# Reworked final phase of the MoE block: expert-pair sum, two layer norms, residual add and output store, done over three token sets spread across VectorE, ScalarE and GpSimd

A Trainium2 kernel in raw Bass, reviewed for correctness before it was run.

## The reference

~~~python
import numpy as np
import jax
import jax.numpy as jnp
def _softmax(x, axis=-1):
    return jax.nn.softmax(x, axis=axis)
def _gelu(x):
    return jax.nn.gelu(x, approximate=True)
def _silu(x):
    return jax.nn.silu(x)
def _sigmoid(x):
    return jax.nn.sigmoid(x)
def _layernorm(x, axis=-1, eps=1e-05):
    m = jnp.mean(x, axis=axis, keepdims=True)
    v = jnp.var(x, axis=axis, keepdims=True)
    return (x - m) / jnp.sqrt(v + eps)
def _scatter_add(tgt, idx, src, axis=0):
    return tgt.at[idx].add(src)
def _segment_sum(src, seg, n):
    return jax.ops.segment_sum(src, seg, n)
kernel_name = 'mk_seq_postln_d1_jaxref_r8_83b021'
def setup_inputs(seed: int=0):
    np.random.seed(seed)
    _w = jnp.asarray
    def _L0_attn_setup():
        import jax, jax.numpy as jnp
        import numpy as np
        B, S, D = (4, 256, 128)
        def _xavier(key, shape):
            bound = float(np.sqrt(6.0 / (shape[0] + shape[1])))
            return jax.random.uniform(key, shape, dtype=jnp.float32, minval=-bound, maxval=bound)
        key = jax.random.key(seed)
        k0, k1, k2, k3 = jax.random.split(key, 4)
        return {'embeddings': jax.random.normal(k0, (B, S, D), dtype=jnp.float32), 'W_Q': _xavier(k1, (D, D)), 'W_K': _xavier(k2, (D, D)), 'W_V': _xavier(k3, (D, D))}
    _L0_attn_in = _L0_attn_setup()
    def _L0_ffn_setup():
        import jax, jax.numpy as jnp
        import numpy as np
        TOP_K = 2
        TEMP = 0.9
        EPS = 1e-05
        B, S, D, F, E = (2, 256, 128, 512, 8)
        def _moe_forward(x, gate_w, gate_b, w1, b1, w2, b2, ln_g, ln_b):
            logits = (x @ gate_w + gate_b) / TEMP
            topk_vals, topk_idx = jax.lax.top_k(logits, TOP_K)
            keep = jax.nn.one_hot(topk_idx, E, dtype=jnp.bool_).any(-2)
            masked = jnp.where(keep, logits, -jnp.inf)
            gate_probs = jax.nn.softmax(masked, axis=-1)
            h = jnp.einsum('bsd,edf->bsef', x, w1) + b1
            h = jax.nn.gelu(h, approximate=False)
            expert_out = jnp.einsum('bsef,efd->bsed', h, w2) + b2
            out = jnp.einsum('bse,bsed->bsd', gate_probs, expert_out)
            mu = out.mean(-1, keepdims=True)
            var = out.var(-1, keepdims=True)
            out = (out - mu) / jnp.sqrt(var + EPS) * ln_g + ln_b
            return out
        key = jax.random.key(seed)
        ks = jax.random.split(key, 4)
        scale_in = 1.0 / np.sqrt(D)
        scale_ff = 1.0 / np.sqrt(F)
        return {'x': jax.random.normal(ks[0], (B, S, D), jnp.float32), 'gate_w': jax.random.normal(ks[1], (D, E), jnp.float32) * scale_in, 'gate_b': jnp.zeros((E,), jnp.float32), 'w1': jax.random.normal(ks[2], (E, D, F), jnp.float32) * scale_in, 'b1': jnp.zeros((E, F), jnp.float32), 'w2': jax.random.normal(ks[3], (E, F, D), jnp.float32) * scale_ff, 'b2': jnp.zeros((E, D), jnp.float32), 'ln_g': jnp.ones((D,), jnp.float32), 'ln_b': jnp.zeros((D,), jnp.float32)}
    _L0_ffn_in = _L0_ffn_setup()
    _d = {'L0_attn_embeddings': _L0_attn_in['embeddings'], 'L0_attn_W_Q': _L0_attn_in['W_Q'], 'L0_attn_W_K': _L0_attn_in['W_K'], 'L0_attn_W_V': _L0_attn_in['W_V'], 'L0_ffn_gate_w': _L0_ffn_in['gate_w'], 'L0_ffn_gate_b': _L0_ffn_in['gate_b'], 'L0_ffn_w1': _L0_ffn_in['w1'], 'L0_ffn_b1': _L0_ffn_in['b1'], 'L0_ffn_w2': _L0_ffn_in['w2'], 'L0_ffn_b2': _L0_ffn_in['b2'], 'L0_ffn_ln_g': _L0_ffn_in['ln_g'], 'L0_ffn_ln_b': _L0_ffn_in['ln_b']}
    _x0 = _d['L0_attn_embeddings']
    _d['L0_attn_embeddings'] = jax.random.normal(jax.random.fold_in(jax.random.key(seed), 1), (8, 512, 128), dtype=_x0.dtype)
    del _x0
    return _d
def reference(L0_attn_embeddings, L0_attn_W_Q, L0_attn_W_K, L0_attn_W_V, L0_ffn_gate_w, L0_ffn_gate_b, L0_ffn_w1, L0_ffn_b1, L0_ffn_w2, L0_ffn_b2, L0_ffn_ln_g, L0_ffn_ln_b):
    def _L0_attn_ref(embeddings, W_Q, W_K, W_V):
        import jax, jax.numpy as jnp
        import numpy as np
        B, S, D = (4, 256, 128)
        def _xavier(key, shape):
            bound = float(np.sqrt(6.0 / (shape[0] + shape[1])))
            return jax.random.uniform(key, shape, dtype=jnp.float32, minval=-bound, maxval=bound)
        _, seq_len, d = embeddings.shape
        Q = embeddings @ W_Q
        K = embeddings @ W_K
        V = embeddings @ W_V
        scale = 1.0 / jnp.sqrt(jnp.float32(d))
        scores = jnp.einsum('bqd,bkd->bqk', Q, K) * scale
        causal = jnp.tril(jnp.ones((seq_len, seq_len), dtype=bool))
        scores = jnp.where(causal[None, :, :], scores, -jnp.inf)
        probs = jax.nn.softmax(scores, axis=-1)
        return jnp.einsum('bqk,bkd->bqd', probs, V)
    def _L0_ffn_ref(x, gate_w, gate_b, w1, b1, w2, b2, ln_g, ln_b):
        import jax, jax.numpy as jnp
        import numpy as np
        TOP_K = 2
        TEMP = 0.9
        EPS = 1e-05
        B, S, D, F, E = (2, 256, 128, 512, 8)
        def _moe_forward(x, gate_w, gate_b, w1, b1, w2, b2, ln_g, ln_b):
            logits = (x @ gate_w + gate_b) / TEMP
            topk_vals, topk_idx = jax.lax.top_k(logits, TOP_K)
            keep = jax.nn.one_hot(topk_idx, E, dtype=jnp.bool_).any(-2)
            masked = jnp.where(keep, logits, -jnp.inf)
            gate_probs = jax.nn.softmax(masked, axis=-1)
            h = jnp.einsum('bsd,edf->bsef', x, w1) + b1
            h = jax.nn.gelu(h, approximate=False)
            expert_out = jnp.einsum('bsef,efd->bsed', h, w2) + b2
            out = jnp.einsum('bse,bsed->bsd', gate_probs, expert_out)
            mu = out.mean(-1, keepdims=True)
            var = out.var(-1, keepdims=True)
            out = (out - mu) / jnp.sqrt(var + EPS) * ln_g + ln_b
            return out
        return _moe_forward(x, gate_w, gate_b, w1, b1, w2, b2, ln_g, ln_b)
    x = L0_attn_embeddings
    x = _layernorm(x + _L0_attn_ref(x, L0_attn_W_Q, L0_attn_W_K, L0_attn_W_V), axis=-1)
    x = _layernorm(x + _L0_ffn_ref(x, L0_ffn_gate_w, L0_ffn_gate_b, L0_ffn_w1, L0_ffn_b1, L0_ffn_w2, L0_ffn_b2, L0_ffn_ln_g, L0_ffn_ln_b), axis=-1)
    return x
_drawn_inputs = setup_inputs
def setup_inputs(seed=0):
    import zlib
    import numpy as np
    out = dict(_drawn_inputs(seed))
    spreads = {'L0_ffn_gate_b': (0.0, 0.1),
     'L0_ffn_b1': (0.0, 0.1),
     'L0_ffn_b2': (0.0, 0.1),
     'L0_ffn_ln_g': (1.0, 0.2),
     'L0_ffn_ln_b': (0.0, 0.1)}
    factors = {}
    for name, (base, spread) in spreads.items():
        noise = np.random.default_rng([zlib.crc32(name.encode()), seed]).standard_normal(out[name].shape)
        drawn = base * np.exp(spread * noise) if base else spread * noise
        out[name] = jnp.asarray(drawn.astype(out[name].dtype))
    for name, factor in factors.items():
        out[name] = (out[name] * factor).astype(out[name].dtype)
    return out
~~~

## The kernel before

This version passed the check below.

Parts that the change does not touch are left out, as marked.

~~~python
from contextlib import ExitStack
import concourse.bass as bass
from concourse import mybir
F32 = mybir.dt.float32
F16 = mybir.dt.float16
BF16 = mybir.dt.bfloat16
I32 = mybir.dt.int32
U32 = mybir.dt.uint32
U8 = mybir.dt.uint8
ALU = mybir.AluOpType
ACT = mybir.ActivationFunctionType
AX = mybir.AxisListType
P = 128
GROUPS = (3, 5)
UNROLL = 8
LAG = 2
TEMPERATURE = 0.9
EPS = 1e-5
WSCALE = 64.0
MASKED = -1e30
RSQRT_MAGIC = float(0x5F3759DF)
def moe_block(nc, emb, W_Q, W_K, W_V, gate_w, gate_b, w1, b1, w2, b2, ln_g, ln_b, out):
    B, S, D = emb.shape
    E, _, F = w1.shape
    TB = S // P
    NT = B * TB
    N = NT * P
    FC = F // P
    TOPK = 2
    SCALE = float(D) ** -0.5
# ... lines 31 to 37 left out
    J = sum(group_tiles)
    PREFILL = J // B
    assert J % B == 0
    ROW = D + 2
    GATE, BACK = D, D + 1
    slots = nc.dram_tensor("slots", [J * P, ROW], F32, kind="Internal").ap()
    returned = nc.dram_tensor("returned", [TOPK * N + J * P, D], F32, kind="Internal").ap()
    ctx = ExitStack()
    with ctx:
        def sb(name, shape, dt=F32):
            return ctx.enter_context(nc.sbuf_tensor(name, shape, dt))
        def sem(name):
            return ctx.enter_context(nc.semaphore(name))
# ... lines 51 to 68 left out
        OFF = [P * i * (i + 1) // 2 for i in range(TB + 1)]
# ... lines 70 to 80 left out
        xnT = sb("xnT", [P, S])
        x1 = sb("x1", [P, NT, D])
        gw = sb("gw", [P, E])
        gb = sb("gb", [P, E])
        lng = sb("lng", [P, D])
        lnb = sb("lnb", [P, D])
        logits = sb("logits", [P, TB, E])
        top = sb("top", [P, TB, E])
        topi = sb("topi", [P, TB, E], U32)
        gap = sb("gap", [P, NT])
        egap = sb("egap", [P, NT])
        p1 = sb("p1", [P, NT])
        chosen = sb("chosen", [P, TOPK, NT, E], F16)
        NG = max(GROUPS) * TB * TOPK
        total = sb("total", [P, NG, E])
# ... lines 96 to 101 left out
        slot_f = sb("slot_f", [P, NG])
        slot_of = sb("slot_of", [P, len(GROUPS), NG], U32)
        HB = 4
        passed = sb("passed", [1, max(group_tiles), E])
        passed_n = sb("passed_n", [1, max(group_tiles)])
        expert_of = sb("expert_of", [1, LAG + J + 2], I32)
        rows = sb("rows", [P, TOPK, NT, ROW])
        W = 2 * F
        wf = sb("wf", [P, W])
        PART = 2 * W + P
        experts = sb("experts", [P, E * PART], F16)
        BW, LO = F + D, 32
        bias_f = sb("bias_f", [LO + E, BW])
        bias_t = sb("bias_t", [LO + E, BW], F16)
        bias = sb("bias", [P, BW], F16)
        y_low = sb("y_low", [P, HB, D])
        slot_x = sb("slot_x", [P, HB, D])
        slot_meta = sb("slot_meta", [P, J, 2])
        slot_xT = sb("slot_xT", [P, 2, 2 * P], F16)
        h = sb("h", [P, 2, F])
        hh, hl = sb("hh", [P, HB, F], F16), sb("hl", [P, HB, F], F16)
        y = sb("y", [P, J, ROW])
        ya, yb = x_in, x_res
        stats2 = sb("stats2", [P, TB, 6])
        moments2 = sb("moments2", [P, TB, 2])
        rstd2 = sb("rstd2", [P, TB])
        res = probs[:, 0:2 * S].rearrange("p (i t d) -> p i t d", i=2, t=TB)
        bank = [ctx.enter_context(nc.psum_tensor(f"bank{i}", [P, 512], F32)) for i in range(8)]
        A0, A1, S01, S2, S3, T0, T1, O = bank
        score = [S01[:, 0:P], S01[:, P:3 * P], S2[:, 0:3 * P], S3[:, 0:4 * P]]
        route = T1
        psT, psH, psY = (A0, A1), (S2, S3), (T0, T1, O, S01)
        const_ready = sem("const_ready")
        ones_ready = sem("ones_ready")
        w_loaded = sem("w_loaded")
        small_loaded = sem("small_loaded")
        x_in_loaded = sem("x_in_loaded")
        x_res_loaded = sem("x_res_loaded")
        ew_loaded = sem("ew_loaded")
        prefilled = sem("prefilled")
        wT_psum, wT_ready = sem("wT_psum"), sem("wT_ready")
        m_psum, m_ready = sem("m_psum"), sem("m_ready")
        xT_psum, xT_ready = sem("xT_psum"), sem("xT_ready")
        g_psum, g_ready = sem("g_psum"), sem("g_ready")
        v_psum, v_ready = sem("v_psum"), sem("v_ready")
        scores_psum, negmax_ready = sem("scores_psum"), sem("negmax_ready")
        probs_ready = sem("probs_ready")
        pT_psum, pT_act, pT_dve = sem("pT_psum"), sem("pT_act"), sem("pT_dve")
        attn_psum, attn_read = sem("attn_psum"), sem("attn_read")
        dve_step = sem("dve_step")
        xn_ready, xnT_psum, xnT_ready = sem("xn_ready"), sem("xnT_psum"), sem("xnT_ready")
        halves_ready, x1_kept = sem("halves_ready"), sem("x1_kept")
        x1b_ready = sem("x1b_ready")
        rows_copied = [sem(f"rows_copied{g}") for g in range(len(GROUPS))]
        logits_psum, logits_read = sem("logits_psum"), sem("logits_read")
        chosen_ready = sem("chosen_ready")
        route_psum, route_read = sem("route_psum"), sem("route_read")
        egap_ready = sem("egap_ready")
        dispatch_ready = sem("dispatch_ready")
        dispatched = [sem(f"dispatched{g}") for g in range(len(GROUPS))]
        ws_ready = sem("ws_ready")
        wh_ready, wl_ready = sem("wh_ready"), sem("wl_ready")
        bias_loaded, bias_ready = sem("bias_loaded"), sem("bias_ready")
        slot_loaded = [sem(f"slot_loaded{s}") for s in range(HB)]
        meta_loaded = sem("meta_loaded")
        wait_held = sem("wait_held")
        slotT_psum, slotT_ready = sem("slotT_psum"), sem("slotT_ready")
        h_psum, gelu_ready, h_split = sem("h_psum"), sem("gelu_ready"), sem("h_split")
        hh_ready = sem("hh_ready")
        y_psum, y_low_ready, y_ready = sem("y_psum"), sem("y_low_ready"), sem("y_ready")
        y_returned = [sem(f"y_returned{g}") for g in range(len(GROUPS))]
        pair_loaded, pair_used = sem("pair_loaded"), sem("pair_used")
        res_ready, stored = sem("res_ready"), [sem(f"stored{i}") for i in range(2)]
        NCONST = 14
        UNITS = 3
        UNIT = [(0, 1), (2,), (3,)]
        block = ctx.enter_context(nc.Block())
        emb_t = emb.rearrange("b (t p) d -> b p t d", p=P)
        out_t = out.rearrange("b (t p) d -> b p t d", p=P)
        def chunks(e, low):
            return experts[:, bass.ds(e * PART, 2 * W)].rearrange("p (c k d) -> p c k d", k=2, d=P)[:, :, low, :]
        @block.sync
        def _(sp):
            def batch(x, b):
                return x[b] if isinstance(b, int) else x[bass.ds(b, 1)].rearrange("a p t d -> (a p) t d")
            def copies(b, group):
                tiles = bass.ds(b * TB, TB)
                sp.wait_ge(xn_ready, b + 1)
                sp.dma_start(x1[:, tiles, :], xn[:]).then_inc(x1_kept, 16)
                sp.wait_ge(halves_ready, b + 1)
                sp.dma_start(rows[:, 1, tiles, 0:D], rows[:, 0, tiles, 0:D]).then_inc(rows_copied[group], 16)
            def load_x_in(b):
                sp.wait_ge(xT_psum, b)
                sp.dma_start(x_in[:], batch(emb_t, b)).then_inc(x_in_loaded, 16)
            def load_x_res(b):
                sp.wait_ge(attn_read, b)
                sp.dma_start(x_res[:], batch(emb_t, b)).then_inc(x_res_loaded, 16)
            def beside_step(b, group):
                load_x_in(b + 2)
                copies(b - 1, group)
                load_x_res(b + 1)
            sp.dma_start(x_in[:], emb_t[0]).then_inc(x_in_loaded, 16)
            sp.dma_start(wq[:], W_Q).then_inc(w_loaded, 16)
            sp.dma_start(wk[:], W_K).then_inc(w_loaded, 16)
            sp.dma_start(wv[:], W_V).then_inc(w_loaded, 16)
            sp.dma_start(x_res[:], emb_t[0]).then_inc(x_res_loaded, 16)
            sp.dma_start(gw[:], gate_w).then_inc(small_loaded, 16)
            for row, src, n in ((gb, gate_b, E), (lng, ln_g, D), (lnb, ln_b, D)):
                sp.dma_start(row[:], src.rearrange("(a e) -> a e", a=1).broadcast_to([P, n])).then_inc(small_loaded, 16)
            for r in (0, LO):
                sp.dma_start(bias_f[r:r + E, 0:F], b1).then_inc(bias_loaded, 16)
# ... lines 213 to 215 left out
            load_x_res(1)
            with sp.Fori(1, GROUPS[0] + 1) as b:
                beside_step(b, 0)
            with sp.Fori(GROUPS[0] + 1, B - 2) as b:
                beside_step(b, 1)
            copies(B - 3, 1)
            load_x_res(B - 1)
            copies(B - 2, 1)
            copies(B - 1, 1)
            for g in range(len(GROUPS)):
                sp.wait_ge(dispatched[g], 16 * TOPK * GROUPS[g] * TB)
                i0, i1 = group_first[g] // UNROLL, (group_first[g] + group_tiles[g]) // UNROLL
                def slot_loads(i, first=False):
                    if not first:
                        sp.wait_ge(meta_loaded, 16 * i)
                    sp.dma_start(slot_meta[:, bass.ds(i * UNROLL, UNROLL), :],
                                 slots[bass.ds(i * (UNROLL * P), UNROLL * P), GATE:ROW]
                                 .rearrange("(j p) w -> p j w", p=P)).then_inc(meta_loaded, 16)
                    first_slot = i * (UNROLL * P) if first else sp.snap(i * (UNROLL * P))
                    for s in range(UNROLL):
                        if not first:
                            sp.wait_ge(slotT_psum, i * UNROLL + (s - HB + 1))
                            sp.sem_inc(wait_held, 1)
                        elif s >= HB:
                            sp.wait_ge(slotT_psum, s - HB + 1)
                        sp.dma_start(slot_x[:, s % HB, :], slots[bass.ds(first_slot + s * P, P), 0:D]).then_inc(slot_loaded[s % HB], 16)
                if i0 == 0:
                    slot_loads(0, first=True)
                    i0 = 1
                with sp.Fori(i0, i1) as i:
                    slot_loads(i)
            for g in range(len(GROUPS)):
                sp.wait_ge(y_returned[g], 16 * group_tiles[g])
                for b in range(group_b0[g], group_b0[g] + GROUPS[g]):
                    if b:
                        sp.wait_ge(pair_used, b)
                    for k, buf in ((0, ya), (1, yb)):
                        r0 = k * N + b * S
                        sp.dma_start(buf[:], returned[r0:r0 + S, :].rearrange("(t p) d -> p t d", p=P)).then_inc(pair_loaded, 16)
            for i in range(2):
                sp.wait_ge(stored[i], 16 * (B // 2))
        @block.tensor
        def _(pe):
            def transpose_x(b):
                pe.wait_ge(x_in_loaded, (b + 1) * 16)
                if not isinstance(b, int) or b:
                    pe.wait_ge(v_ready, b)
                for t in range(TB):
                    m = nc.tensor.transpose(A0[:, t * P:(t + 1) * P], x_in[:, t, :], ident[:])
                m.then_inc(xT_psum, 1)
            def project_g(b):
                pe.wait_ge(xT_ready, b + 1)
                nc.tensor.matmul(A0[:], mqk[:], xT[:], start=True, stop=True).then_inc(g_psum, 1)
            def project_v(b):
                pe.wait_ge(g_ready, b + 1)
                for t in range(TB):
                    m = nc.tensor.matmul(A0[:, t * P:(t + 1) * P], xT[:, t * P:(t + 1) * P], wv[:], start=True, stop=True)
                m.then_inc(v_psum, 1)
            def scores(b):
                pe.wait_ge(g_ready, b + 1)
                if not isinstance(b, int) or b:
                    pe.wait_ge(probs_ready, b * UNITS)
# ... lines 278 to 282 left out
            def transpose_probs(b, u):
# ... lines 284 to 293 left out
                for i in UNIT[u]:
                    for j in range(i + 1):
                        o = OFF[i] + j * P
                        m = nc.tensor.transpose(bk[:, o - o0:o - o0 + P], probs[:, o:o + P], ident[:])
                m.then_inc(pT_psum, 1)
            def weigh_values(b, u):
                if u == 1:
                    pe.wait_ge(pT_dve, b + 1)
                else:
                    pe.wait_ge(pT_act, b * 2 + (1 if u == 0 else 2))
                if u == 0:
                    pe.wait_ge(v_ready, b + 1)
# ... lines 306 to 346 left out
            def prefix_sums(g):
# ... lines 348 to 358 left out
                nc.tensor.matmul(halves[0][:, 0:w].rearrange("p (k c) -> p k c", k=TOPK), before[:], picked, start=True, stop=True)
                nc.tensor.matmul(halves[1][:, 0:w].rearrange("p (k c) -> p k c", k=TOPK), ones_h[:], picked, start=True, stop=True).then_inc(route_psum, 1)
            pe.wait_ge(const_ready, NCONST)
            pe.wait_ge(w_loaded, 48)
# ... lines 363 to 372 left out
            ROUTE_AT = group_b0[1] + 2
# ... lines 374 to 445 left out
        def _(act):
            def copy_g(b):
                act.wait_ge(g_psum, b + 1)
                nc.scalar.activation(gT[:], A0[:], ACT.Copy).then_inc(g_ready, 1)
            def copy_v(b):
                act.wait_ge(v_psum, b + 1)
                nc.scalar.activation(v[:].rearrange("p t d -> p (t d)"), A0[:], ACT.Copy).then_inc(v_ready, 1)
            def copy_xnT(b):
                act.wait_ge(xnT_psum, b + 1)
                nc.scalar.activation(xnT[:], A1[:], ACT.Copy).then_inc(xnT_ready, 1)
            def copy_probsT(b, u):
                act.wait_ge(pT_psum, b * UNITS + (u + 1))
                a, n = OFF[UNIT[u][0]], OFF[UNIT[u][-1] + 1] - OFF[UNIT[u][0]]
                nc.scalar.activation(probsT[:, a:a + n], T0[:, 0:n], ACT.Copy).then_inc(pT_act, 1)
            def exponentials(b):
                for u in range(UNITS):
                    act.wait_ge(negmax_ready, b * UNITS + (u + 1))
                    for i in UNIT[u]:
                        col = bass.ds(b * TB + i, 1)
# ... lines 465 to 467 left out
            def copy_xT(b):
                act.wait_ge(xT_psum, b + 1)
                nc.scalar.activation(xT[:], A0[:], ACT.Copy).then_inc(xT_ready, 1)
            def load_expert(e):
                if not isinstance(e, int) or e:
                    act.wait_ge(wl_ready, e)
                act.dma_start(wf[:, 0:F], w1[bass.ds(e, 1)].rearrange("a p f -> (a p) f")).then_inc(ew_loaded, 16)
                act.dma_start(wf[:, F:W].rearrange("p (c d) -> p c d", c=FC),
                             w2[bass.ds(e, 1)].rearrange("a (c p) d -> p (a c) d", p=P)).then_inc(ew_loaded, 16)
# ... lines 477 to 479 left out
            def weights_high(e):
                act.wait_ge(ws_ready, e + 1)
                nc.scalar.activation(chunks(e, 0), wf[:].rearrange("p (c d) -> p c d", d=P), ACT.Copy).then_inc(wh_ready, 1)
            def step(b, first=False, last=False):
# ... lines 484 to 498 left out
            def gate_exp(g):
                t0, n = group_b0[g] * TB, GROUPS[g] * TB
                act.wait_ge(chosen_ready, group_b0[g] + GROUPS[g])
                nc.scalar.activation(egap[:, t0:t0 + n], gap[:, t0:t0 + n], ACT.Exp,
                                     scale=1.0 / TEMPERATURE).then_inc(egap_ready, 1)
            load_expert(0)
            act.wait_ge(const_ready, NCONST)
            act.wait_ge(wT_psum, 1)
            nc.scalar.activation(wqkT[:], A1[:, 0:2 * P], ACT.Copy).then_inc(wT_ready, 1)
            act.wait_ge(m_psum, 1)
            nc.scalar.activation(mqk[:], A1[:, 2 * P:3 * P], ACT.Copy, scale=SCALE).then_inc(m_ready, 1)
            copy_xT(0)
            copy_g(0)
# ... lines 512 to 514 left out
            ROUTE_AT = group_b0[1] + 2
            with act.Fori(1, ROUTE_AT) as b:
                step(b)
            gate_exp(0)
            with act.Fori(ROUTE_AT, B - 1) as b:
                step(b)
            step(B - 1, last=True)
            copy_xnT(B - 1)
            gate_exp(1)
            def copy_slots(j, s):
                act.wait_ge(slotT_psum, j + 1)
                nc.scalar.activation(slot_xT[:, s % 2, :], psT[s % 2][:, 0:P].bitcast(F16), ACT.Copy).then_inc(slotT_ready, 1)
            def gelu(j, s):
                act.wait_ge(h_psum, j + 1)
                nc.scalar.activation(h[:, s % 2, :], psH[s % 2][:], ACT.Gelu, scale=1.0 / WSCALE).then_inc(gelu_ready, 1)
            def weigh_low(j, s):
                nc.scalar.activation(y_low[:, s % HB, :], psY[s % HB][:, D:2 * D], ACT.Copy,
                                     scale=slot_meta[:, bass.ds(j, 1), 0:1].rearrange("p a d -> p (a d)")).then_inc(y_low_ready, 1)
            def body(i, last=False):
                act.wait_ge(meta_loaded, (i + 1) * 16)
                for s in range(UNROLL):
                    if s < UNROLL - 1 or not last:
                        copy_slots(i * UNROLL + (s + 1), s + 1)
                    gelu(i * UNROLL + s, s)
                    if not isinstance(i, int) or i or s >= LAG:
                        weigh_low(i * UNROLL + (s - LAG), (s - LAG) % UNROLL)
            copy_slots(0, 0)
            body(0)
            with act.Fori(1, J // UNROLL - 1) as i:
                body(i)
            body(J // UNROLL - 1, last=True)
            for s in range(LAG):
                act.wait_ge(y_psum, J - LAG + s + 1)
                weigh_low(J - LAG + s, (J - LAG + s) % UNROLL)
            for b in range(B):
                act.wait_ge(res_ready, b + 1)
                act.dma_start(out_t[b], res[:, b % 2]).then_inc(stored[b % 2], 16)
        @block.vector
        def _(dve):
            chain = [0]
            def link(ins):
                chain[0] += 1
                ins.then_inc(dve_step, 1)
                dve.wait_ge(dve_step, chain[0])
            def maxima(b):
                for u in range(UNITS):
                    dve.wait_ge(scores_psum, b * UNITS + (u + 1))
                    for i in UNIT[u]:
                        m = nc.vector.reduce_max(negmax[:, bass.ds(b * TB + i, 1)], score[i], AX.X, negate=True)
                    m.then_inc(negmax_ready, 1)
            def copy_probsT(b):
                dve.wait_ge(pT_psum, b * UNITS + 2)
                a, n = OFF[2], OFF[3] - OFF[2]
                nc.vector.tensor_copy(probsT[:, a:a + n], T1[:, 0:n]).then_inc(pT_dve, 1)
            def residual(b):
                dve.wait_ge(attn_psum, b + 1)
                nc.vector.reciprocal(rinv[:], rowsum[:, bass.ds(b * TB, TB)])
                dve.drain()
                dve.wait_ge(x_res_loaded, (b + 1) * 16)
                for t in range(TB):
                    m = nc.vector.scalar_tensor_tensor(out=z[:, t, :], in0=O[:, t * P:(t + 1) * P], scalar=rinv[:, t:t + 1],
                                                       in1=x_res[:, t, :], op0=ALU.mult, op1=ALU.add)
                m.then_inc(attn_read, 1)
            def rsqrt_step(i, r, variance, tmp):
                v = nc.vector
                if i == 0:
                    v.tensor_scalar(r.bitcast(I32), variance.bitcast(I32), -0.5, RSQRT_MAGIC, ALU.mult, ALU.add)
                elif i in (1, 5):
                    v.tensor_tensor(tmp, r, r, ALU.mult)
                elif i == 2:
                    v.tensor_tensor(tmp, tmp, variance, ALU.mult)
                elif i == 3:
                    v.scalar_tensor_tensor(out=tmp, in0=tmp, scalar=-10.0 / 3.0, in1=tmp, op0=ALU.add, op1=ALU.mult)
                elif i == 4:
                    v.scalar_tensor_tensor(out=r, in0=tmp, scalar=5.0, in1=r, op0=ALU.add, op1=ALU.mult)
                elif i == 6:
                    v.scalar_tensor_tensor(out=tmp, in0=tmp, scalar=-0.5 * 0.375 ** 3, in1=variance, op0=ALU.mult, op1=ALU.mult)
                else:
                    v.scalar_tensor_tensor(out=r, in0=tmp, scalar=1.5 * 0.375, in1=r, op0=ALU.add, op1=ALU.mult)
            def norm_and_choose(b, norm=True, choose=True):
                v = nc.vector
# ... lines 596 to 601 left out
                if choose:
                    dve.wait_ge(logits_psum, b)
                    v.tensor_tensor(logits[:], A1[:, 0:TB * E].rearrange("p (t e) -> p t e", t=TB),
                                    gb[:].rearrange("p (a e) -> p a e", a=1).broadcast_to([P, TB, E]), ALU.add).then_inc(logits_read, 1)
                dve.drain()
                if norm:
# ... lines 608 to 628 left out
                if norm:
# ... lines 630 to 643 left out
                    dve.drain()
                    v.tensor_tensor(halves[:, 0, tiles, D:2 * D], xn[:], halves[:, 0, tiles, 0:D], ALU.subtract).then_inc(halves_ready, 1)
            def step(b, first=False, last=False):
                copy_probsT(b)
# ... lines 648 to 651 left out
            def split_biases():
                dve.wait_ge(bias_loaded, 64)
                v, low = nc.vector, slice(LO, LO + E)
                v.tensor_scalar(bias_f[low, :], bias_f[low, :], WSCALE, None, ALU.mult).then_inc(bias_ready, 1)
                v.tensor_scalar(bias[0:E, :], bias_f[0:E, :], WSCALE, None, ALU.mult).then_inc(bias_ready, 1)
                dve.wait_ge(bias_ready, 2)
                v.tensor_copy(bias_t[low, :], bias_f[low, :]).then_inc(bias_ready, 1)
                dve.wait_ge(bias_ready, 3)
                v.tensor_tensor(bias[low, :], bias_f[low, :], bias_t[low, :], ALU.subtract).then_inc(bias_ready, 2)
            def assign(g):
                t0, n = group_b0[g] * TB, GROUPS[g] * TB
# ... lines 663 to 696 left out
                link(nc.vector.tensor_scalar(p1[:, t0:t0 + n], egap[:, t0:t0 + n], WSCALE, WSCALE, ALU.mult, ALU.add))
                link(nc.vector.reciprocal(p1[:, t0:t0 + n], p1[:, t0:t0 + n]))
                col = lambda k: rows[:, k, t0:t0 + n, GATE]
                nc.vector.tensor_copy(col(0), p1[:, t0:t0 + n])
                link(nc.vector.tensor_tensor(col(1), p1[:, t0:t0 + n], egap[:, t0:t0 + n], ALU.mult))
                nc.vector.memset(rinv[0:1, 0:1], 0.0).then_inc(dispatch_ready, 1)
            nc.vector.memset(ones[:], 1.0).then_inc(ones_ready, 1)
# ... lines 704 to 707 left out
            ROUTE_AT = group_b0[1] + 2
# ... lines 709 to 718 left out
            def split(i, s):
                dve.wait_ge(gelu_ready, i * UNROLL + (s + 1))
                nc.vector.tensor_copy(hh[:, s % HB, :], h[:, s % 2, :])
                dve.drain()
                nc.vector.tensor_tensor(hl[:, s % HB, :], h[:, s % 2, :], hh[:, s % HB, :], ALU.subtract).then_inc(h_split, 1)
            def weigh(j, s):
                tile = bass.ds(j, 1)
                flat = "p a d -> p (a d)"
                dve.wait_ge(y_low_ready, j + 1)
                nc.vector.scalar_tensor_tensor(out=y[:, tile, 0:D].rearrange(flat), in0=psY[s % HB][:, 0:D],
                                               scalar=slot_meta[:, tile, 0:1].rearrange(flat), in1=y_low[:, s % HB, :],
                                               op0=ALU.mult, op1=ALU.add).then_inc(y_ready, 1)
            def body(i):
                dve.wait_ge(meta_loaded, (i + 1) * 16)
                for s in range(UNROLL):
                    split(i, s)
                    if not isinstance(i, int) or i or s >= LAG:
                        weigh(i * UNROLL + (s - LAG), (s - LAG) % UNROLL)
            body(0)
            with dve.Fori(1, J // UNROLL) as i:
                body(i)
            for s in range(LAG):
                weigh(J - LAG + s, (J - LAG + s) % UNROLL)
            def norm_stats(src, st, mo, rs):
                for t in range(TB):
                    m = nc.vector.bn_stats(st[:, t, :], src[:, t, :])
                dve.drain()
                for t in range(TB):
                    m = nc.vector.bn_aggr(mo[:, t, :], st[:, t, :])
                dve.drain()
                nc.vector.tensor_scalar(var[:].rearrange("p (t a) -> p t a", a=1), mo[:, :, 1:2], EPS, None, ALU.add)
                for i in range(8):
                    dve.drain()
                    rsqrt_step(i, rs[:], var[:], square[:])
                dve.drain()
            for b in range(B):
                if b:
                    dve.wait_ge(res_ready, b)
                dve.wait_ge(pair_loaded, 32 * (b + 1))
                link(nc.vector.tensor_tensor(z[:], ya[:], yb[:], ALU.add))
                norm_stats(z, stats, moments, rstd)
                for t in range(TB):
                    ins = nc.vector.tensor_scalar(z[:, t, :], z[:, t, :], moments[:, t, 0:1], rstd[:, t:t + 1],
                                                  ALU.subtract, ALU.mult)
                link(ins)
                link(nc.vector.tensor_tensor(z[:], z[:], lng[:].rearrange("p (a d) -> p a d", a=1).broadcast_to([P, TB, D]), ALU.mult))
                if b == 0:
                    dve.wait_ge(x1b_ready, 1)
                nc.vector.tensor_tensor(z[:], z[:], x1[:, b * TB:(b + 1) * TB, :], ALU.add).then_inc(pair_used, 1)
                dve.wait_ge(pair_used, b + 1)
                norm_stats(z, stats2, moments2, rstd2)
                if b >= 2:
                    dve.wait_ge(stored[b % 2], 16 * (b // 2))
                for t in range(TB):
                    ins = nc.vector.tensor_scalar(res[:, b % 2, t, :], z[:, t, :], moments2[:, t, 0:1], rstd2[:, t:t + 1],
                                                  ALU.subtract, ALU.mult)
                ins.then_inc(res_ready, 1)
        @block.gpsimd
        def _(pool):
            made = sem("made")
            g = nc.gpsimd
            g.memset(ident[:], 0.0).then_inc(made, 1)
            g.memset(wscale[:], WSCALE).then_inc(const_ready, 1)
            g.memset(mask[:], 0.0).then_inc(made, 1)
            g.memset(before[:], 1.0).then_inc(made, 1)
            g.memset(ones_h[:], 1.0).then_inc(const_ready, 1)
            pool.wait_ge(made, 3)
            g.affine_select(out=ident[:], in_=ident[:], compare_op=ALU.not_equal, fill=1.0, base=0,
                            pattern=[[-1, P]], channel_multiplier=1).then_inc(const_ready, 1)
            g.affine_select(out=mask[:], in_=mask[:], compare_op=ALU.is_ge, fill=MASKED, base=0,
                            pattern=[[-1, P]], channel_multiplier=1).then_inc(const_ready, 1)
            g.affine_select(out=before[:], in_=before[:], compare_op=ALU.is_gt, fill=0.0, base=0,
                            pattern=[[1, P]], channel_multiplier=-1).then_inc(const_ready, 1)
            pool.wait_ge(const_ready, 5)
            g.tensor_copy(ident_h[:], ident[:]).then_inc(const_ready, 1)
            g.tensor_copy(ident_b[:], ident[:]).then_inc(const_ready, 1)
            g.iota(expert_id[:], [[1, E]], base=0, channel_multiplier=0, allow_small_or_imprecise_dtypes=True).then_inc(const_ready, 1)
            g.iota(tile_start[:], [[P, max(group_tiles)]], base=0, channel_multiplier=0,
                   allow_small_or_imprecise_dtypes=True).then_inc(const_ready, 1)
            g.iota(rows[:, :, :, BACK].bitcast(I32), [[N, TOPK], [P, NT]], base=0, channel_multiplier=1).then_inc(const_ready, 1)
            g.memset(y[:], 0.0).then_inc(made, 1)
            pool.wait_ge(made, 4)
            g.iota(y[:, :, BACK].bitcast(I32), [[P, J]], base=TOPK * N, channel_multiplier=1).then_inc(const_ready, 1)
            g.memset(expert_of[:], 0).then_inc(const_ready, 1)
            g.memset(bias[:], 0.0).then_inc(const_ready, 1)
            by_expert = experts[:].rearrange("p (e m) -> p e m", e=E)[:, :, 2 * W:PART]
            g.memset(by_expert, 0.0).then_inc(made, 1)
            pool.wait_ge(made, 5)
            g.affine_select(out=by_expert, in_=by_expert, compare_op=ALU.not_equal, fill=1.0, base=0,
                            pattern=[[-1, E], [0, P]], channel_multiplier=1).then_inc(made, 1)
            pool.wait_ge(made, 6)
            g.affine_select(out=by_expert, in_=by_expert, compare_op=ALU.not_equal, fill=1.0, base=-LO,
                            pattern=[[-1, E], [0, P]], channel_multiplier=1).then_inc(const_ready, 1)
            def split_weights(e):
                pool.wait_ge(ew_loaded, e * 32 + 32)
                g.tensor_tensor(wf[:], wf[:], wscale[:].broadcast_to([P, W]), ALU.mult).then_inc(ws_ready, 1)
                pool.wait_ge(wh_ready, e + 1)
                g.tensor_tensor(chunks(e, 1), wf[:].rearrange("p (c d) -> p c d", d=P), chunks(e, 0), ALU.subtract).then_inc(wl_ready, 1)
            def dispatch(gr, t0, t1):
                n = GROUPS[gr] * TB
                for t in range(t0, t1):
                    for k in range(TOPK):
                        c = k * n + t
                        g.indirect_dma_start(slots, bass.IndirectOffsetOnAxis(ap=slot_of[:, gr, c:c + 1], axis=0),
                                             rows[:, k, group_b0[gr] * TB + t, :], None).then_inc(dispatched[gr], 16)
            split_first = group_b0[1] + 2
            with pool.Fori(0, split_first) as e:
                split_weights(e)
            parts = E - split_first
            for i in range(parts):
                split_weights(split_first + i)
                if i == 0:
                    pool.wait_ge(dispatch_ready, 1)
                    pool.wait_ge(prefilled, 16 * -(-group_tiles[0] // PREFILL))
                    pool.wait_ge(rows_copied[0], 16 * GROUPS[0])
                n = GROUPS[0] * TB
                dispatch(0, n * i // parts, n * (i + 1) // parts)
            pool.wait_ge(dispatch_ready, 2)
            pool.wait_ge(prefilled, 16 * B)
            pool.wait_ge(rows_copied[1], 16 * GROUPS[1])
            dispatch(1, 0, GROUPS[1] * TB)
            pool.wait_ge(x1_kept, 16 * B)
            for b in range(B):
                tiles = slice(b * TB, (b + 1) * TB)
                ins = g.tensor_tensor(x1[:, tiles, :], x1[:, tiles, :], lnb[:].rearrange("p (a d) -> p a d", a=1).broadcast_to([P, TB, D]),
                                      ALU.add)
            ins.then_inc(x1b_ready, 1)
            for gr in range(len(GROUPS)):
                for j in range(group_first[gr], group_first[gr] + group_tiles[gr]):
                    pool.wait_ge(y_ready, j + 1)
                    g.indirect_dma_start(returned, bass.IndirectOffsetOnAxis(ap=slot_meta[:, j, 1:2].bitcast(U32), axis=0),
                                         y[:, j, 0:D], None).then_inc(y_returned[gr], 16)
_INS = ["L0_attn_embeddings", "L0_attn_W_Q", "L0_attn_W_K", "L0_attn_W_V", "L0_ffn_gate_w", "L0_ffn_gate_b",
        "L0_ffn_w1", "L0_ffn_b1", "L0_ffn_w2", "L0_ffn_b2", "L0_ffn_ln_g", "L0_ffn_ln_b"]
def kernel(**inputs):
    import numpy as _np
    import concourse.bacc as _bacc
    from concourse import mybir as _mybir
    from concourse.bass_utils import run_bass_kernel_spmd as _run
    nc = _bacc.Bacc("TRN2", target_bir_lowering=False, num_devices=1)
    arrays, args = {}, []
    for name in _INS:
        a = _np.ascontiguousarray(inputs[name])
        arrays[f"in_{name}_dram"] = a
        args.append(nc.dram_tensor(f"in_{name}_dram", a.shape, _mybir.dt.from_np(a.dtype), kind="ExternalInput").ap())
    shape = arrays["in_L0_attn_embeddings_dram"].shape
    args.append(nc.dram_tensor("out_0_dram", shape, _mybir.dt.float32, kind="ExternalOutput").ap())
    moe_block(nc, *args)
    r = _run(nc, [arrays], core_ids=[0])
    return r.results[0]["out_0_dram"]
~~~

## The change

The tail of the kernel, which ran batch by batch almost wholly on VectorE, now runs over three large token sets. The returned expert rows are loaded into the spent `rows` buffer through the `pair` views. VectorE adds the two rows and computes the moments, ScalarE applies each normalisation as `scale * x + bias`, and GpSimd multiplies by `lng` and adds the residual `x1`. Each set is handed on in two halves, so that the engines and the output stores overlap.

~~~diff
--- before.py
+++ after.py
@@ -120,13 +120,15 @@
         slot_xT = sb("slot_xT", [P, 2, 2 * P], F16)
         h = sb("h", [P, 2, F])
         hh, hl = sb("hh", [P, HB, F], F16), sb("hl", [P, HB, F], F16)
         y = sb("y", [P, J, ROW])
-        ya, yb = x_in, x_res
-        stats2 = sb("stats2", [P, TB, 6])
-        moments2 = sb("moments2", [P, TB, 2])
-        rstd2 = sb("rstd2", [P, TB])
-        res = probs[:, 0:2 * S].rearrange("p (i t d) -> p i t d", i=2, t=TB)
+        mid = (group_b0[1] * TB + NT) // 2
+        SETS = [(0, group_b0[1] * TB, 0), (group_b0[1] * TB, mid, 1), (mid, NT, 1)]
+        pair = [rows[:, k, :, 0:D] for k in range(TOPK)]
+        sum_stats = sb("sum_stats", [P, NT, 6])
+        sum_moments = sb("sum_moments", [P, NT, 2])
+        sum_var, sum_tmp = sb("sum_var", [P, NT]), sb("sum_tmp", [P, NT])
+        sum_rstd, sum_shift = sb("sum_rstd", [P, NT]), sb("sum_shift", [P, NT])
         bank = [ctx.enter_context(nc.psum_tensor(f"bank{i}", [P, 512], F32)) for i in range(8)]
         A0, A1, S01, S2, S3, T0, T1, O = bank
         score = [S01[:, 0:P], S01[:, P:3 * P], S2[:, 0:3 * P], S3[:, 0:4 * P]]
         route = T1
@@ -169,10 +171,12 @@
         h_psum, gelu_ready, h_split = sem("h_psum"), sem("gelu_ready"), sem("h_split")
         hh_ready = sem("hh_ready")
         y_psum, y_low_ready, y_ready = sem("y_psum"), sem("y_low_ready"), sem("y_ready")
         y_returned = [sem(f"y_returned{g}") for g in range(len(GROUPS))]
-        pair_loaded, pair_used = sem("pair_loaded"), sem("pair_used")
-        res_ready, stored = sem("res_ready"), [sem(f"stored{i}") for i in range(2)]
+        pair_loaded = [sem(f"pair_loaded{i}") for i in range(len(SETS))]
+        moments_ready, normed = sem("moments_ready"), sem("normed")
+        scaled, summed = sem("scaled"), sem("summed")
+        res_ready, stored = sem("res_ready"), sem("stored")
         NCONST = 14
         UNITS = 3
         UNIT = [(0, 1), (2,), (3,)]
         block = ctx.enter_context(nc.Block())
@@ -243,18 +247,21 @@
                     slot_loads(0, first=True)
                     i0 = 1
                 with sp.Fori(i0, i1) as i:
                     slot_loads(i)
-            for g in range(len(GROUPS)):
+            for i, (t0, t1, g) in enumerate(SETS):
                 sp.wait_ge(y_returned[g], 16 * group_tiles[g])
-                for b in range(group_b0[g], group_b0[g] + GROUPS[g]):
-                    if b:
-                        sp.wait_ge(pair_used, b)
-                    for k, buf in ((0, ya), (1, yb)):
-                        r0 = k * N + b * S
-                        sp.dma_start(buf[:], returned[r0:r0 + S, :].rearrange("(t p) d -> p t d", p=P)).then_inc(pair_loaded, 16)
-            for i in range(2):
-                sp.wait_ge(stored[i], 16 * (B // 2))
+                for k in range(TOPK):
+                    r0 = k * N
+                    sp.dma_start(pair[k][:, t0:t1, :],
+                                 returned[r0 + t0 * P:r0 + t1 * P, :].rearrange("(t p) d -> p t d", p=P)).then_inc(pair_loaded[i], 16)
+            out_p = out.rearrange("b (t p) d -> p (b t) d", p=P)
+            for i, (t0, t1, g) in enumerate(SETS):
+                half = (t0 + t1) // 2
+                for j, (u0, u1) in enumerate(((t0, half), (half, t1))):
+                    sp.wait_ge(res_ready, 2 * i + j + 1)
+                    sp.dma_start(out_p[:, u0:u1, :], pair[1][:, u0:u1, :]).then_inc(stored, 16)
+            sp.wait_ge(stored, 16 * 2 * len(SETS))
         @block.tensor
         def _(pe):
             def transpose_x(b):
                 pe.wait_ge(x_in_loaded, (b + 1) * 16)
@@ -545,11 +552,19 @@
             body(J // UNROLL - 1, last=True)
             for s in range(LAG):
                 act.wait_ge(y_psum, J - LAG + s + 1)
                 weigh_low(J - LAG + s, (J - LAG + s) % UNROLL)
-            for b in range(B):
-                act.wait_ge(res_ready, b + 1)
-                act.dma_start(out_t[b], res[:, b % 2]).then_inc(stored[b % 2], 16)
+            def normalise(i, second):
+                t0, t1, g = SETS[i]
+                act.wait_ge(moments_ready, len(SETS) * second + i + 1)
+                for u0, u1 in ((t0, (t0 + t1) // 2), ((t0 + t1) // 2, t1)):
+                    for t in range(u0, u1):
+                        m = nc.scalar.activation(pair[second][:, t, :], pair[0][:, t, :], ACT.Identity,
+                                                 bias=sum_shift[:, t:t + 1], scale=sum_rstd[:, t:t + 1])
+                    m.then_inc(res_ready if second else normed, 1)
+            for second in (0, 1):
+                for i in range(len(SETS)):
+                    normalise(i, second)
         @block.vector
         def _(dve):
             chain = [0]
             def link(ins):
@@ -738,42 +753,33 @@
             with dve.Fori(1, J // UNROLL) as i:
                 body(i)
             for s in range(LAG):
                 weigh(J - LAG + s, (J - LAG + s) % UNROLL)
-            def norm_stats(src, st, mo, rs):
-                for t in range(TB):
-                    m = nc.vector.bn_stats(st[:, t, :], src[:, t, :])
+            def set_moments(i, second):
+                t0, t1, g = SETS[i]
+                rstd_, var_, tmp_ = sum_rstd[:, t0:t1], sum_var[:, t0:t1], sum_tmp[:, t0:t1]
+                one = "p (t a) -> p t a"
+                for t in range(t0, t1):
+                    nc.vector.bn_stats(sum_stats[:, t, :], pair[0][:, t, :])
                 dve.drain()
-                for t in range(TB):
-                    m = nc.vector.bn_aggr(mo[:, t, :], st[:, t, :])
+                for t in range(t0, t1):
+                    nc.vector.bn_aggr(sum_moments[:, t, :], sum_stats[:, t, :])
                 dve.drain()
-                nc.vector.tensor_scalar(var[:].rearrange("p (t a) -> p t a", a=1), mo[:, :, 1:2], EPS, None, ALU.add)
-                for i in range(8):
+                nc.vector.tensor_scalar(var_.rearrange(one, a=1), sum_moments[:, t0:t1, 1:2], EPS, None, ALU.add)
+                for k in range(8):
                     dve.drain()
-                    rsqrt_step(i, rs[:], var[:], square[:])
+                    rsqrt_step(k, rstd_, var_, tmp_)
                 dve.drain()
-            for b in range(B):
-                if b:
-                    dve.wait_ge(res_ready, b)
-                dve.wait_ge(pair_loaded, 32 * (b + 1))
-                link(nc.vector.tensor_tensor(z[:], ya[:], yb[:], ALU.add))
-                norm_stats(z, stats, moments, rstd)
-                for t in range(TB):
-                    ins = nc.vector.tensor_scalar(z[:, t, :], z[:, t, :], moments[:, t, 0:1], rstd[:, t:t + 1],
-                                                  ALU.subtract, ALU.mult)
-                link(ins)
-                link(nc.vector.tensor_tensor(z[:], z[:], lng[:].rearrange("p (a d) -> p a d", a=1).broadcast_to([P, TB, D]), ALU.mult))
-                if b == 0:
-                    dve.wait_ge(x1b_ready, 1)
-                nc.vector.tensor_tensor(z[:], z[:], x1[:, b * TB:(b + 1) * TB, :], ALU.add).then_inc(pair_used, 1)
-                dve.wait_ge(pair_used, b + 1)
-                norm_stats(z, stats2, moments2, rstd2)
-                if b >= 2:
-                    dve.wait_ge(stored[b % 2], 16 * (b // 2))
-                for t in range(TB):
-                    ins = nc.vector.tensor_scalar(res[:, b % 2, t, :], z[:, t, :], moments2[:, t, 0:1], rstd2[:, t:t + 1],
-                                                  ALU.subtract, ALU.mult)
-                ins.then_inc(res_ready, 1)
+                nc.vector.scalar_tensor_tensor(out=sum_shift[:, t0:t1].rearrange(one, a=1), in0=sum_moments[:, t0:t1, 0:1], scalar=-1.0,
+                                               in1=rstd_.rearrange(one, a=1), op0=ALU.mult, op1=ALU.mult).then_inc(moments_ready, 1)
+            for i, (t0, t1, g) in enumerate(SETS):
+                dve.wait_ge(pair_loaded[i], 16 * TOPK)
+                nc.vector.tensor_tensor(pair[0][:, t0:t1, :], pair[0][:, t0:t1, :], pair[1][:, t0:t1, :], ALU.add)
+                dve.drain()
+                set_moments(i, 0)
+            for i in range(len(SETS)):
+                dve.wait_ge(summed, 2 * (i + 1))
+                set_moments(i, 1)
         @block.gpsimd
         def _(pool):
             made = sem("made")
             g = nc.gpsimd
@@ -847,8 +853,19 @@
                 for j in range(group_first[gr], group_first[gr] + group_tiles[gr]):
                     pool.wait_ge(y_ready, j + 1)
                     g.indirect_dma_start(returned, bass.IndirectOffsetOnAxis(ap=slot_meta[:, j, 1:2].bitcast(U32), axis=0),
                                          y[:, j, 0:D], None).then_inc(y_returned[gr], 16)
+            n = 0
+            for t0, t1, _ in SETS:
+                half = (t0 + t1) // 2
+                for u0, u1 in ((t0, half), (half, t1)):
+                    n += 1
+                    z_ = pair[0][:, u0:u1, :]
+                    pool.wait_ge(normed, n)
+                    g.tensor_tensor(z_, z_, lng[:].rearrange("p (a d) -> p a d", a=1).broadcast_to([P, u1 - u0, D]),
+                                    ALU.mult).then_inc(scaled, 1)
+                    pool.wait_ge(scaled, n)
+                    g.tensor_tensor(z_, z_, x1[:, u0:u1, :], ALU.add).then_inc(summed, 1)
 _INS = ["L0_attn_embeddings", "L0_attn_W_Q", "L0_attn_W_K", "L0_attn_W_V", "L0_ffn_gate_w", "L0_ffn_gate_b",
         "L0_ffn_w1", "L0_ffn_b1", "L0_ffn_w2", "L0_ffn_b2", "L0_ffn_ln_g", "L0_ffn_ln_b"]
 def kernel(**inputs):
     import numpy as _np
~~~

## The check

The check is the build for the chip, then a run in the instruction-level simulator with its race detector on. The run must end, and the outputs must be finite and agree with the reference within bounds. The ways it can end:

A. it passes
B. a data race: two accesses to the same memory (SBUF, PSUM or DRAM) that nothing orders, a PSUM bank conflict among them
C. a semaphore race: a wait that different increments can meet, or an increment or clear that is not ordered with a wait and can change what the wait sees
D. deadlock or hang: instructions wait on each other for ever, whether the build finds the cycle, the simulator stops, or the run times out
E. NaN or inf turns up in an output or on the way
F. wrong values: finite, but they differ from the reference by more than the check allows
G. a read of memory that was never written or still holds another tile's data, or an access out of bounds
H. the build refuses the kernel: no space, an operand or instruction that the hardware rules do not allow, or a check of the builder such as low-precision accumulation
I. the chip stops the program with an error

## The review, before the run

Numbers used: TB=4, NT=32, N=4096, `group_b0[1]`=3 and `mid`=22. `SETS` is therefore (0,12,0), (12,22,1), (22,32,1), with halves split at 6, 17 and 27. The halves cover 0..32 with no gap, and none is empty.

**Reuse of `rows` as `pair`.** The earlier readers are the dispatch DMAs, the row copy and VectorE's subtract that makes `halves`. Before any slot load, SP runs `sp.wait_ge(dispatched[g], 16 * TOPK * GROUPS[g] * TB)` for both groups, so every dispatch has landed before the first pair load. Pool issued the dispatches after `rows_copied` and `dispatch_ready`, so the copy and VectorE's accesses are ordered too. The GATE and BACK columns lie outside `0:D`.

**`returned`.** Set 0 waits for all of `y_returned[0]`, and sets 1 and 2 wait for all of `y_returned[1]`. Reading group 0 while group 1 is still being scattered also happened in the version that passed. Row `k*N + t*P + p` lands in `pair[k][p, t]`, which matches the BACK iota and the layout of `x1`.

**Semaphore counts.**
- `pair_loaded[i]`: two DMAs give 32, and the wait is for 16*TOPK=32, the full count.
- `moments_ready`: VectorE makes six increments in set order. ScalarE waits for 1,2,3 and then 4,5,6.
- `normed`, `scaled`, `summed`: six increments each. Pool waits n=1..6, and VectorE waits for 2, 4, 6.
- `res_ready`: six increments from ScalarE, waited for as `2 * i + j + 1`.
- `stored`: six DMAs give 96, and the final wait is for 96.

Each counter has one producing engine or is waited for in full, so no other increment can satisfy a wait.

**Deadlock.** VectorE and ScalarE both finish the first round for all sets before the second. Pool reaches `normed` only after all its scatters, which need nothing from this tail. SP issues all loads before it waits for `res_ready`. There is no cycle.

**`pair[0]`.** The writers in turn are SP, the VectorE add, ScalarE in place, the Pool multiply and the Pool add. VectorE drains after its add and increments `moments_ready` only at the end of `set_moments`. The old code already relied on that form of hand-over for `halves`. Pool waits on `scaled` between its two dependent instructions.

**`pair[1]`.** ScalarE overwrites it in the second round, after VectorE's read, by way of `moments_ready`. SP stores a half while ScalarE writes another, and their tile ranges are disjoint.

**`sum_rstd`, `sum_shift`.** Round two overwrites a set only after `summed` reaches 2(i+1). That follows both `normed` increments of the set, so ScalarE has finished reading.

**`x1`, the place that deserves the least trust.** The wait on `x1b_ready` is gone, and Pool now reads what Pool wrote. The Trainium skill's GPSIMD reference warns that consecutive Pool instructions do not synchronise the cores. Here `pool.wait_ge(scaled, n)` stands before every read of `x1`. The multiply behind `scaled` follows the bias adds in the same queue, so its completion covers them. The old code likewise let one increment on the last of eight adds cover all eight. The access is also partition-local.

**`lng` on Pool.** No direct wait on `small_loaded` is shown here. VectorE used `lng` and Pool used `lnb` from the same load batch before, and the wait on `normed` carries VectorE's history.

**Numerics.** `sum_shift` is `(mean * -1) * rstd`, so Identity gives `(x - mean) * rstd`. The reciprocal-root steps are unchanged and keep a drain between them. `lnb` is already in `x1`.

**Build.** New SBUF is 1536 bytes per partition, against 144 freed. A rough total of about 200 KB leaves room under the roughly 208 KiB usable. In `out_p`, `(b t)` merges because the b stride of 65536 is 4 × 16384. Bias and scale are F32 [P,1] operands. Vector inputs all start at partition 0.

Chances: A 88%, B 4%, C 1%, D 1%, E 0.5%, F 1.5%, G 1%, H 2.5%, I 0.5%.

Forecast: A

## The result

The version passed the check.

## Why

The run decides that the version passes. No run with a wait removed is shown, so the slips below are argued from the code and were not run.

**Reuse of `rows`.** The tail loads `returned` into `pair[k] = rows[:, k, :, 0:D]`, which the dispatch DMAs read earlier. SP passes `sp.wait_ge(dispatched[g], 16 * TOPK * GROUPS[g] * TB)` for both groups, at 384 and 640, before its first pair load. Those are the full counts of 24 and 40 DMAs. A lower count could let a slot load read `slots` while rows are still being dispatched.

**One load semaphore per set.** `pair_loaded[i]` receives 32 from two DMAs, and VectorE waits for 32. The loads of different sets have no wait on their consumption between them. With one shared semaphore, increments from a later set could help meet an earlier set's wait. The Trainium skill's page on DMA bandwidth and descriptors describes that fault for DMAs in flight that share a semaphore. `stored` is shared by six DMAs, but SP waits only for the total of 96.

**Order of the two rounds.** `moments_ready` is one counter for six events. VectorE produces them as sets 0, 1, 2 of the first round, then sets 0, 1, 2 of the second. ScalarE waits for `len(SETS) * second + i + 1` in the same order, so each value stands for one event. If VectorE ran both rounds of set 0 first, the value 2 would release ScalarE on set 1 before that set's moments existed.

**Overwriting the statistics.** The second round rewrites `sum_rstd` and `sum_shift` for a set that ScalarE read in the first. VectorE first waits for `summed` at `2 * (i + 1)`. Pool raises `summed` only after `pool.wait_ge(normed, n)`, so both halves have been normalised. Waiting for `2 * i + 1` would protect only the first half. ScalarE could still be reading the second half's scale and bias.

**The chain through `pair[0]`.** VectorE adds, drains, takes the moments and raises `moments_ready` on its last instruction. ScalarE rewrites each half in place and raises `normed`. Pool multiplies, waits on `scaled`, then adds `x1` and raises `summed`. Without the `scaled` wait, nothing explicit would order the add after the multiply.

**The dropped `x1b_ready` wait.** The reader of `x1` moved from VectorE to Pool, which also wrote the `lnb` sums. Every read follows a multiply placed after those sums in Pool's queue, and `pool.wait_ge(scaled, n)` waits for that multiply. The old increment remains with no waiter in the printed code, which is harmless.

**`pair[1]` as output buffer.** ScalarE writes it only after `moments_ready` reaches 4, long after VectorE's add has read it. Each store waits for its own half, and no half is written again.

**Numerics.** `sum_shift` is `-mean * rstd`, so `scale * x + bias` is, up to rounding, the same normalisation as subtract then multiply.

The evidence does not settle how much margin remains in SBUF or in the numeric bounds. Some allocations, the load wait that covers `lng`, and some earlier uses of `rows` lie in lines left out. The pass shows only that these were acceptable in this run.

## On a chip

No chip run is shown, so the pass leaves the gain in speed open, together with the accuracy of ScalarE's Identity step on silicon. The Trainium skill's GPSIMD reference puts two-input elementwise work at about twice VectorE's time, and this change moves a multiply and an add to Pool.

## The review in hindsight

The forecast was right. The deciding step was matching each counter's producer order with its waits, above all `moments_ready` over its six events, and then showing that `summed` at 2(i+1) guards the rewrite of `sum_rstd`. Treating the dropped `x1b_ready` wait as the least trusted place, and closing it with `pool.wait_ge(scaled, n)`, was also sound.

Three statements are looser than they read. "Before any slot load, SP runs" the `dispatched` wait "for both groups" is not what the loop does. The wait for group 1 comes after group 0's slot loads, inside `for g in range(len(GROUPS))`. Both waits still precede the first pair load, so the conclusion stands.

"A rough total of about 200 KB" cannot be derived from the printed code, since `group_tiles` and several allocations are left out. Only the change of 1536 bytes against 144 is counted.

The ordering of `lng` is argued through VectorE's history, but the wait on `small_loaded` that this needs is in no printed line.

## What to carry to other kernels

When a tail is spread over several engines in two rounds, write out the order in which each shared counter is raised and compare it with the order of the waits. For every scratch buffer that the second round rewrites, find the wait that proves the first round's last reader has finished, and check that its count covers every part of the split. When a cross-engine wait disappears because the reader moved onto the writer's engine, look for a completion wait that still orders the two. Give DMAs that may be in flight together separate semaphores, or wait only for the full total, where a later one's increments could help meet an earlier one's wait.
